# A change to a kernel

A Trainium2 kernel in raw Bass. Each change is traced through the code before it is run; then its result is given, and at the end why.

## The inputs

From the reference program:

~~~python
kernel_name = 'mk_seq_postln_d1_jaxref_r4_ce3286'
_drawn_inputs = setup_inputs
def setup_inputs(seed: int=0):
    np.random.seed(seed)
    _w = jnp.asarray
    def _L0_attn_setup():
        import jax, jax.numpy as jnp
        import numpy as np
        NUM_HEADS = 16
        ENCODER_DIM = 256
        HEAD_DIM = ENCODER_DIM // NUM_HEADS
        BATCH, SEQ_LEN = (2, 512)
        def alibi_slopes(num_heads):
            x = (2.0 ** 8) ** (1.0 / num_heads)
            return jnp.asarray([1.0 / x ** (i + 1) for i in range(num_heads)], dtype=jnp.float32)
        key = jax.random.key(seed)
        ks = jax.random.split(key, 9)
        d = ENCODER_DIM
        s = 0.02
        return {'inputs': jax.random.normal(ks[0], (BATCH, SEQ_LEN, d), dtype=jnp.float32), 'Wq': jax.random.normal(ks[1], (d, d), dtype=jnp.float32) * s, 'bq': jax.random.normal(ks[2], (d,), dtype=jnp.float32) * s, 'Wk': jax.random.normal(ks[3], (d, d), dtype=jnp.float32) * s, 'bk': jax.random.normal(ks[4], (d,), dtype=jnp.float32) * s, 'Wv': jax.random.normal(ks[5], (d, d), dtype=jnp.float32) * s, 'bv': jax.random.normal(ks[6], (d,), dtype=jnp.float32) * s, 'Wo': jax.random.normal(ks[7], (d, d), dtype=jnp.float32) * s, 'bo': jax.random.normal(ks[8], (d,), dtype=jnp.float32) * s}
    _L0_attn_in = _L0_attn_setup()
    def _L0_ffn_setup():
        import jax, jax.numpy as jnp
        import numpy as np
        E = 8
        key = jax.random.key(seed)
        k0, k1, k2, k3 = jax.random.split(key, 4)
        B, S, H, F = (4, 1024, 256, 1024)
        x = jax.random.normal(k0, (B, S, H), jnp.float32)
        Wr = jax.random.normal(k1, (E, H), jnp.float32) * 0.02
        W1 = jax.random.normal(k2, (E, H, F), jnp.float32) * 0.02
        b1 = jnp.zeros((E, F), jnp.float32)
        W2 = jax.random.normal(k3, (E, F, H), jnp.float32) * 0.02
        b2 = jnp.zeros((E, H), jnp.float32)
        return {'x': x, 'Wr': Wr, 'W1': W1, 'b1': b1, 'W2': W2, 'b2': b2}
    _L0_ffn_in = _L0_ffn_setup()
    _d = {'L0_attn_inputs': _L0_attn_in['inputs'], 'L0_attn_Wq': _L0_attn_in['Wq'], 'L0_attn_bq': _L0_attn_in['bq'], 'L0_attn_Wk': _L0_attn_in['Wk'], 'L0_attn_bk': _L0_attn_in['bk'], 'L0_attn_Wv': _L0_attn_in['Wv'], 'L0_attn_bv': _L0_attn_in['bv'], 'L0_attn_Wo': _L0_attn_in['Wo'], 'L0_attn_bo': _L0_attn_in['bo'], 'L0_ffn_Wr': _L0_ffn_in['Wr'], 'L0_ffn_W1': _L0_ffn_in['W1'], 'L0_ffn_b1': _L0_ffn_in['b1'], 'L0_ffn_W2': _L0_ffn_in['W2'], 'L0_ffn_b2': _L0_ffn_in['b2']}
    _x0 = _d['L0_attn_inputs']
    _d['L0_attn_inputs'] = jax.random.normal(jax.random.fold_in(jax.random.key(seed), 1), (16, 512, 256), dtype=_x0.dtype)
    del _x0
    return _d
def setup_inputs(seed=0):
    import zlib
    import numpy as np
    out = dict(_drawn_inputs(seed))
    spreads = {'L0_ffn_b1': (0.0, 0.8), 'L0_ffn_b2': (0.0, 0.601)}
    factors = {'L0_attn_Wq': 8.0,
     'L0_attn_bq': 35.298,
     'L0_attn_Wk': 8.0,
     'L0_attn_bk': 64.0,
     'L0_attn_bv': 8.0,
     'L0_attn_bo': 2.939,
     'L0_ffn_Wr': 8.0,
     'L0_ffn_W1': 3.968,
     'L0_ffn_W2': 3.695}
    for name, (base, spread) in spreads.items():
        noise = np.random.default_rng([zlib.crc32(name.encode()), seed]).standard_normal(out[name].shape)
        drawn = base * np.exp(spread * noise) if base else spread * noise
        out[name] = jnp.asarray(drawn.astype(out[name].dtype))
    for name, factor in factors.items():
        out[name] = (out[name] * factor).astype(out[name].dtype)
    return out
~~~

## The kernel

This version passes the check below. Parts that the changes do not touch are left out, as marked.

~~~python
from contextlib import ExitStack
import concourse.bass as bass
from concourse import mybir
F32 = mybir.dt.float32
F32R = mybir.dt.float32r
ALU = mybir.AluOpType
ACT = mybir.ActivationFunctionType
AX_X = mybir.AxisListType.X
P = 128
BATCH, SEQ, DIM = 16, 512, 256
HEADS, HEAD_DIM = 16, 16
TILES = SEQ // P
CH = DIM // P
GROUPS = HEADS // 4
EXPERTS, HIDDEN = 8, 1024
HC = HIDDEN // P
EPS = 1e-5
QSCALE = HEAD_DIM ** -0.5
HALF = 64
PAIRS = HEADS // 2
Q_HIGH, Q_LOW = (0, 2), (2, 1)
K_HIGH, K_LOW = (1, 2), (0, 1)
ROW_BIAS = 3 * HEAD_DIM
ROW_MAX = ROW_BIAS + 2
ROWS_MAX = ROW_MAX
ROWS_EXP = ROW_MAX + 2
LOADS = 12 * 16
M_LOADS = 4 * 16
STEPS = 64
USES = ((3, "v", 0), (11, "v", 1), (15, "nm", 1), (19, "proj", 0), (27, "proj", 1), (35, "proj", 2), (39, "nm", 0),
        (43, "proj", 3), (51, "wo", 0), (59, "wo", 1))
LATE = ("proj", "wo")
SPLIT_AT = {11: 0, 14: 1}
INVERT_AT = {8: 0, 10: 1, 18: 2, 22: 3}
CTX_HIGH_AT = 37
CTX_LOW_AT = {40: 0, 46: 1}
LN_AT = {54: 0, 62: 1}
NORM_AT = {5: 0, 7: 1}
KEPT = 2
MOVES = 5 * 16
PRESENT = {"proj": (-2, 13), "v": (-1, 14), ("nm", 0): (-1, 14), ("nm", 1): (0, 15),
           "wo": (1, 16)}
FIRST, LAST = -2, BATCH
def within(s, lo, hi):
    return lo <= s <= hi
def uses_of(s):
    return [(u, kind, i) for u, kind, i in USES if within(s, *PRESENT[(kind, i) if kind == "nm" else kind])]
def used(s, kind, i):
    order = [(k, j) for _, k, j in uses_of(s)]
    here = order.index((kind, i)) + 1
    return sum(len(uses_of(r)) for r in range(FIRST, s)) + here
class Linear:
    def __init__(self, pair, step, start):
        self.pair, self.step, self.start = pair, step, start
    def __add__(self, n):
        return Linear(self.pair, self.step, self.start + n)
    def __sub__(self, n):
        return self + -n
    def __mul__(self, n):
        return Linear(self.pair, self.step * n, self.start * n)
def count(x):
    return x.pair * x.step + x.start if isinstance(x, Linear) else x
def wait(eng, semaphore, x):
    if isinstance(x, Linear) or x > 0:
        eng.wait_ge(semaphore, count(x))
def attention(nc, io, y1, q_parts_dram, k_parts_dram, rows_dram, inv_dram):
    with ExitStack() as ctx:
        def sb(name, shape, dt=F32):
            return ctx.enter_context(nc.sbuf_tensor(name, shape, dt))
        def ps(name, shape):
            return ctx.enter_context(nc.psum_tensor(name, shape, F32))
        def sem(name):
            return ctx.enter_context(nc.semaphore(name))
        ident = sb("ident", [P, P])
        w_hi = sb("w_hi", [P, 4, CH, DIM], F32R)
        w_lo = sb("w_lo", [P, 4, CH, DIM], F32R)
        b_qk = sb("b_qk", [P, 2, CH])
        bv = sb("bv", [P, CH])
        bo = sb("bo", [P, DIM])
        xt = sb("xt", [P, CH, SEQ])
        xt_hi = sb("xt_hi", [P, CH, SEQ], F32R)
        xt_lo = sb("xt_lo", [P, CH, SEQ], F32R)
        parts = [sb(f"{n}_parts", [P, 2, CH, SEQ], F32R) for n in "qk"]
        qs = [sb(f"qs{i}", [P, PAIRS, SEQ], F32R) for i in range(2)]
        ks = [sb(f"ks{i}", [P, PAIRS, SEQ], F32R) for i in range(2)]
        vals = [sb(f"vals{i}", [P, TILES, HEADS, 32]) for i in range(2)]
        mx = sb("mx", [P, CH, TILES, 8])
        m_parts = [sb(f"m_parts{f}", [8, 2, SEQ], F32R) for f in range(CH)]
        probs = sb("probs", [P, 8, SEQ])
        ctx_t = sb("ctx_t", [P, KEPT, SEQ])
        ctx_rows = sb("ctx_rows", [P, CH, SEQ])
        sums = sb("sums", [HEADS, SEQ])
        inv = sb("inv", [HEADS, SEQ])
        inv_wide = sb("inv_wide", [P, CH, SEQ])
        ct_hi = sb("ct_hi", [P, CH, SEQ], F32R)
        ct_lo = sb("ct_lo", [P, CH, SEQ], F32R)
        x_res = sb("x_res", [P, TILES, DIM])
        res = sb("res", [P, TILES, DIM])
        stats = sb("stats", [P, TILES, 6])
        moments = sb("moments", [P, TILES, 2])
        rstd = sb("rstd", [P, TILES])
        power = sb("power", [P, TILES])
        normed = sb("normed", [P, TILES, DIM])
        ps_exp = [ps(f"ps_exp{i}", [P, SEQ]) for i in range(2)]
        ps_pv = ps("ps_pv", [P, SEQ])
        ps_max = [ps(f"ps_max{i}", [P, 2, SEQ]) for i in range(2)]
        ps_side = ps("ps_side", [P, SEQ])
        ident_in = sem("ident_in")
        const_in = sem("const_in")
        weight_in = sem("weight_in")
        rows_in = sem("rows_in")
        rows_set = sem("rows_set")
        weight_hi = sem("weight_hi")
        weight_lo = sem("weight_lo")
        cleared = sem("cleared")
        bv_wide = sem("bv_wide")
        bo_full = sem("bo_full")
        bo_ready = sem("bo_ready")
        x_in = sem("x_in")
        xres_in = sem("xres_in")
        xres_ready = sem("xres_ready")
# ... lines 122 to 125 left out
        part_high = sem("part_high")
        ct_high = sem("ct_high")
        nm_high = sem("nm_high")
        ct_low = sem("ct_low")
        ctx_moved = [sem(f"ctx_moved{i}") for i in range(KEPT)]
        inv_done = sem("inv_done")
        inv_saved = sem("inv_saved")
        inv_landed = sem("inv_landed")
        ctx_scaled = sem("ctx_scaled")
        saved = [[sem(f"{n}{f}_saved") for f in range(CH)] for n in "qk"]
        landed = [sem(f"landed{f}") for f in range(CH)]
        max_full = sem("max_full")
        max_read = sem("max_read")
        m_landed = [sem(f"m_landed{f}") for f in range(CH)]
        exp_full = sem("exp_full")
        exp_done = sem("exp_done")
        pv_done = sem("pv_done")
# ... lines 143 to 155 left out
        w_raw = [probs[:, i, :].rearrange("p (c n) -> p c n", c=CH) for i in range(4)]
        bv_cols = inv_wide[:, 0, 0:DIM].rearrange("p (c m) -> p c m", c=CH)
        block = ctx.enter_context(nc.Block())
        def slots(eng, slot):
            for s in range(FIRST, LAST + 2):
                slot(s, s % 2)
        def has_a(s):
            return within(s, -2, BATCH - 3)
        def has_m(s):
            return within(s, -1, BATCH - 2)
        def has_e(s):
            return within(s, 0, BATCH - 1)
        def has_w(s):
            return within(s, 1, BATCH)
        def uses_at(s, u):
            return [(kind, i) for at, kind, i in uses_of(s) if at == u]
        @block.sync
        def _(sync):
# ... lines 174 to 185 left out
            for i in range(2):
                for odd in range(2):
                    row = HALF * odd + ROW_BIAS
                    sync.dma_start(qs[i][row:row + 2].bitcast(F32), rows_dram[2:4, odd]).then_inc(rows_set, 16)
                    sync.dma_start(ks[i][row:row + 4].bitcast(F32), rows_dram[:, odd]).then_inc(rows_set, 16)
            def save(s, f, k):
                a = s + 2
                wait(sync, landed[f], a * LOADS)
                for dram in ((q_parts_dram, k_parts_dram)[k],):
                    for part in range(2):
                        if part == 0:
                            sync.wait_ge(part_high, a * 4 + 2 * f + k + 1)
                        else:
                            sync.wait_ge(side_read, used(s, "proj", 2 * f + k))
                        sync.dma_start(dram[part, 8 * f:8 * f + 8], parts[k][:, part, f, :].bitcast(F32)).then_inc(saved[k][f], 16)
            def load(a, e, f):
                for k, dram, stack, blocks in ((0, q_parts_dram, qs, (Q_HIGH, Q_LOW)), (1, k_parts_dram, ks, (K_HIGH, K_LOW))):
                    sync.wait_ge(saved[k][f], a * 32 + 32)
                    for part in range(2):
                        first, times = blocks[part]
                        for odd in range(2):
                            for again in range(times):
                                row = HALF * odd + (first + again) * HEAD_DIM
                                sync.dma_start(
                                    stack[e][row:row + HEAD_DIM, 4 * f:4 * f + 4, :].bitcast(F32),
                                    dram[part, 8 * f:8 * f + 8].rearrange("(c t) r n -> t r c n", t=2)[odd]
                                    ).then_inc(landed[f], 16)
            def maxima(s, e, f):
                sync.wait_ge(side_read, used(s, "nm", f))
                for odd in range(2):
                    for part in range(2):
                        row = HALF * odd + ROW_MAX + part
                        sync.dma_start(qs[e][row:row + 1, 4 * f:4 * f + 4, :].bitcast(F32),
                                       m_parts[f][4 * odd:4 * odd + 4, part:part + 1, :].bitcast(F32)).then_inc(m_landed[f], 16)
            def move(b, g):
                sync.wait_ge(ctx_kept, b * GROUPS + g + 1)
                wait(sync, ct_low, b * 2)
                for j in range(4):
                    row = (4 * g + j) * HEAD_DIM % P
                    sync.dma_start(ctx_rows[row:row + HEAD_DIM, g // 2, :],
                                   ctx_t[32 * j:32 * j + HEAD_DIM, g % KEPT, :]).then_inc(ctx_moved[g % KEPT], 16)
                sync.dma_start(sums[4 * g:4 * g + 4, :], ctx_t[HEAD_DIM:P:32, g % KEPT, :]).then_inc(ctx_moved[g % KEPT], 16)
            def widen(b):
                sync.wait_ge(inv_done, b * 4 + 4)
                sync.dma_start(inv_dram, inv[:]).then_inc(inv_saved, 16)
                sync.wait_ge(inv_saved, b * 16 + 16)
                for c in range(CH):
                    sync.dma_start(inv_wide[:, c, :], inv_dram[8 * c:8 * c + 8].rearrange("h (a n) -> h a n", a=1).to_broadcast([8, HEAD_DIM, SEQ])
                                   ).then_inc(inv_landed, 16)
            def slot(s, e):
                if has_w(s):
                    if s > 1:
                        sync.wait_ge(side_read, used(s - 1, "wo", 1))
                    sync.dma_start(x_res[:], x_view[s - 1]).then_inc(xres_in, 16)
                    move(s - 1, GROUPS - 1)
                if has_m(s):
                    wait(sync, exp_full, s * STEPS)
                    load(s + 1, 1 - e, 1)
                if has_w(s - 1):
                    sync.wait_ge(ln_done, s * 2 - 2)
                    sync.dma_start(y_view[s - 2], normed[:]).then_inc(y_saved, 16)
                if has_w(s):
                    widen(s - 1)
                if has_e(s):
                    maxima(s, e, 1)
                if has_a(s):
                    sync.wait_ge(xt_low, s * 2 + 6)
                    if s + 3 < BATCH:
                        sync.dma_start(xt[:], xt_view[s + 3]).then_inc(x_in, 16)
                    save(s, 0, 0)
                if has_e(s):
                    move(s, 0)
                if has_a(s):
                    save(s, 0, 1)
                if has_e(s):
                    move(s, 1)
                if has_a(s):
                    wait(sync, exp_full, s * STEPS + STEPS // 2)
                    load(s + 2, e, 0)
                if has_m(s):
                    maxima(s, 1 - e, 0)
                if has_e(s):
                    move(s, 2)
                if has_a(s):
                    save(s, 1, 0)
                    save(s, 1, 1)
            slots(sync, slot)
            sync.wait_ge(y_saved, BATCH * 16)
        @block.tensor
        def _(pe):
            pe.wait_ge(ident_in, 16)
            def three_products(out, pairs):
                n = len(pairs)
                for i, (l_hi, l_lo, r_hi, r_lo) in enumerate(pairs):
                    nc.tensor.matmul(out, l_hi, r_hi, start=i == 0, stop=False)
                    nc.tensor.matmul(out, l_hi, r_lo, start=False, stop=False)
                    last = nc.tensor.matmul(out, l_lo, r_hi, start=False, stop=i == n - 1)
                return last
            def scores_for_exp(b, e, u):
                tick, j = u // 4, u % 4
                head, kt = 4 * (tick // 4) + j, tick % 4
                c, low = head // 2, HALF * (head % 2)
                if u % (STEPS // 2) == 0:
                    pe.wait_ge(m_landed[u // (STEPS // 2)], b * M_LOADS + M_LOADS)
                wait(pe, exp_done, b * STEPS + u - 1)
                nc.tensor.matmul(ps_exp[u % 2][:], ks[e][low:low + ROWS_EXP, c, kt * P:(kt + 1) * P],
                                 qs[e][low:low + ROWS_EXP, c, :], start=True, stop=True).then_inc(exp_full, 1)
            def probs_times_values(b, e, tick):
                g, kt = tick // 4, tick % 4
                if kt == 0:
                    wait(pe, ctx_kept, b * GROUPS + g)
                pe.wait_ge(exp_done, b * STEPS + 4 * tick + 4)
                for j in range(4):
                    last = nc.tensor.matmul(ps_pv[32 * j:32 * j + 32, :], vals[e][:, kt, 4 * g + j, :],
                                            probs[:, 4 * (tick % 2) + j, :], start=kt == 0, stop=kt == 3)
                last.then_inc(pv_done, 1)
            def scores_for_max(a, e, n):
                c, qt = n // TILES, n % TILES
                if n % 16 == 0:
                    pe.wait_ge(landed[n // 16], a * LOADS + LOADS)
                wait(pe, max_read, a * 32 + n - 1)
                for odd in (1, 0):
                    low = HALF * odd
                    last = nc.tensor.matmul(ps_max[n % 2][:, odd, :], qs[e][low:low + ROWS_MAX, c, qt * P:(qt + 1) * P],
                                            ks[e][low:low + ROWS_MAX, c, :], start=True, stop=True)
                last.then_inc(max_full, 1)
            def fill(kind, i, s):
                wait(pe, side_read, used(s, kind, i) - 1)
                if kind == "proj":
                    if s == FIRST and i == 0:
# ... lines 316 to 326 left out
                if kind == "wo":
                    pe.wait_ge(ct_low, s * 2)
                    for h in range(2):
                        t = slice((2 * i + h) * P, (2 * i + h + 1) * P)
                        last = three_products(ps_side[:, h * DIM:(h + 1) * DIM], [
                            (ct_hi[:, c, t], ct_lo[:, c, t], w_hi[:, 3, c], w_lo[:, 3, c]) for c in range(CH)])
                if kind == "nm":
                    pe.wait_ge(max_read, (s if i else s + 1) * 32 + 16 + 16 * i)
# ... lines 335 to 337 left out
            def values_bias():
                pe.wait_ge(bv_wide, CH)
                pe.wait_ge(weight_in, 16 * 4)
                for c in range(CH):
                    last = nc.tensor.matmul(ps_pv[:, 0:DIM], bv_cols[:, c], w_raw[3][:, c], start=c == 0, stop=c == CH - 1)
                last.then_inc(bo_full, 1)
            def slot(s, e):
# ... lines 345 to 347 left out
                if s == 0:
                    pe.wait_ge(bo_ready, 1)
                    pe.wait_ge(cleared, 4)
                for u in range(STEPS):
                    if has_e(s):
                        scores_for_exp(s, e, u)
                    if u % 4 == 1:
                        if u > 1 and has_e(s):
                            probs_times_values(s, e, u // 4 - 1)
                        if u == 1 and has_w(s):
                            probs_times_values(s - 1, 1 - e, 15)
                    if u % 2 == 0 and has_m(s):
                        scores_for_max(s + 1, 1 - e, u // 2)
                    for kind, i in uses_at(s, u):
                        fill(kind, i, s)
            slots(pe, slot)
        @block.scalar
        def _(act):
            act.wait_ge(const_in, 16 * 7)
            act.wait_ge(weight_hi, 5)
            def exponential(b, e, u):
                tick = u // 4
                if u % 4 == 0:
                    wait(act, pv_done, b * 16 + tick - 1)
                act.wait_ge(exp_full, b * STEPS + u + 1)
                nc.scalar.activation(probs[:, u % 8, :], ps_exp[u % 2][:], ACT.Exp).then_inc(exp_done, 1)
            def keep_context(b, s, g):
                act.wait_ge(pv_done, b * 16 + 4 * g + 4)
                wait(act, ctx_moved[g % KEPT], (b * GROUPS + g) // KEPT * MOVES)
                nc.scalar.activation(ctx_t[:, g % KEPT, :], ps_pv[:], ACT.Copy).then_inc(ctx_kept, 1)
            def context_high(s):
                act.wait_ge(ctx_scaled, s)
                if s > 1:
                    act.wait_ge(side_full, used(s - 1, "wo", 1))
                nc.scalar.activation(ct_hi[:], ctx_rows[:], ACT.Copy).then_inc(ct_high, 1)
            def input_high(i, s):
                if i == 0:
                    act.wait_ge(x_in, s * 16 + 48)
                    if has_m(s):
                        act.wait_ge(side_full, used(s, "v", 1))
                nc.scalar.activation(xt_hi[:, i], xt[:, i], ACT.Copy).then_inc(xt_high, 1)
            def read(kind, i, s, e):
                act.wait_ge(side_full, used(s, kind, i))
                if kind == "proj":
                    k, f = i % 2, i // 2
                    wait(act, saved[k][f], s * 32 + 64)
                    nc.scalar.activation(parts[k][:, 0, f, :], ps_side[:], ACT.Identity,
                                         bias=b_qk[:, k, f:f + 1]).then_inc(part_high, 1)
                if kind == "v":
                    if i == 0:
                        wait(act, pv_done, s * 16)
                    nc.scalar.activation(vals[1 - e][:, 2 * i:2 * i + 2, :, 0:HEAD_DIM],
                                         ps_side[:].rearrange("p (t h d) -> p t h d", t=2, h=HEADS), ACT.Copy).then_inc(side_read, 1)
                if kind == "nm":
                    wait(act, m_landed[i], (s if i else s + 1) * M_LOADS)
                    nc.scalar.activation(m_parts[i][:, 0, :], ps_side[0:8, :], ACT.Copy, scale=-1.0).then_inc(nm_high, 1)
            def slot(s, e):
                if s == -1:
                    act.wait_ge(cleared, 4)
                for u in range(STEPS):
                    if has_e(s):
                        exponential(s, e, u)
                        if u % 16 == 2 and u > 16:
                            keep_context(s, s, u // 16 - 1)
                    if u == 2 and has_w(s):
                        keep_context(s - 1, s, GROUPS - 1)
                    for kind, i in uses_at(s, u):
                        if kind in ("proj", "v", "nm"):
                            read(kind, i, s, e)
                    if u == CTX_HIGH_AT and has_w(s):
                        context_high(s)
                    if u in SPLIT_AT and has_a(s):
                        input_high(SPLIT_AT[u], s)
            slots(act, slot)
        @block.vector
        def _(dve):
# ... lines 424 to 426 left out
            for i in range(2):
                nc.vector.memset(vals[i][:, :, :, HEAD_DIM:HEAD_DIM + 1], 1.0).then_inc(cleared, 1)
            dve.wait_ge(weight_in, 16 * 4)
            for i in range(4):
                scale = QSCALE if i == 0 else 1.0
                nc.vector.tensor_scalar(w_hi[:, i], w_raw[i], scale, None, ALU.mult).then_inc(weight_hi, 1)
                dve.wait_ge(weight_hi, i + 1)
                nc.vector.scalar_tensor_tensor(out=w_lo[:, i], in0=w_raw[i], scalar=scale, in1=w_hi[:, i].bitcast(F32),
                                               op0=ALU.mult, op1=ALU.subtract).then_inc(weight_lo, 1)
            dve.wait_ge(const_in, 16 * 7)
            nc.vector.tensor_scalar(b_qk[:, 0], b_qk[:, 0], QSCALE, None, ALU.mult).then_inc(weight_hi, 1)
            for c in range(CH):
                nc.vector.tensor_copy(bv_cols[:, c], bv[:, c:c + 1].to_broadcast([P, P])).then_inc(bv_wide, 1)
            dve.wait_ge(weight_hi, 5)
            def row_max(a, n):
                c, qt = n // TILES, n % TILES
                dve.wait_ge(max_full, a * 32 + n + 1)
                nc.vector.tensor_reduce(mx[:, c // 4, qt, :].rearrange("p (o c) -> p o c", o=2)[:, :, c % 4:c % 4 + 1],
                                        ps_max[n % 2][:], AX_X, ALU.max).then_inc(max_read, 1)
            def read(kind, i, s, e):
                if kind == "proj":
                    k, f = i % 2, i // 2
                    dve.wait_ge(part_high, s * 4 + 8 + i + 1)
                    nc.vector.scalar_tensor_tensor(out=parts[k][:, 1, f, :], in0=ps_side[:], scalar=b_qk[:, k, f:f + 1],
                                                   in1=parts[k][:, 0, f, :].bitcast(F32), op0=ALU.add, op1=ALU.subtract).then_inc(side_read, 1)
                if kind == "wo":
                    dve.wait_ge(side_full, used(s, kind, i))
                    if i == 0:
                        dve.wait_ge(xres_ready, s)
                        wait(dve, ln_done, (s - 1) * 2)
                    nc.vector.tensor_tensor(res[:, 2 * i:2 * i + 2, :], ps_side[:].rearrange("p (t d) -> p t d", t=2),
                                            x_res[:, 2 * i:2 * i + 2, :], ALU.add).then_inc(side_read, 1)
                if kind == "nm":
                    b = s if i else s + 1
                    dve.wait_ge(nm_high, s * 2 + 1 + (1 if i else 2))
                    nc.vector.scalar_tensor_tensor(out=m_parts[i][:, 1, :], in0=ps_side[0:8, :], scalar=-1.0, in1=m_parts[i][:, 0, :].bitcast(F32),
                                                   op0=ALU.mult, op1=ALU.subtract).then_inc(side_read, 1)
            def invert(i, s):
                if i == 0:
                    for r in range(KEPT):
                        dve.wait_ge(ctx_moved[r], s * GROUPS // KEPT * MOVES)
                    wait(dve, inv_saved, (s - 1) * 16)
                q = slice(i * P, (i + 1) * P)
                nc.vector.reciprocal(inv[:, q], sums[:, q]).then_inc(inv_done, 1)
            def context_low(i, s):
                dve.wait_ge(ct_high, s)
                nc.vector.tensor_tensor(ct_lo[:, i], ctx_rows[:, i], ct_hi[:, i].bitcast(F32), ALU.subtract).then_inc(ct_low, 1)
            def input_low(i, s):
                dve.wait_ge(xt_high, s * 2 + 4 + i + 1)
                nc.vector.tensor_tensor(xt_lo[:, i], xt[:, i], xt_hi[:, i].bitcast(F32), ALU.subtract).then_inc(xt_low, 1)
            def statistics(i, s):
                w = s - 1
                dve.wait_ge(side_read, used(s, "wo", i))
                for t in (2 * i, 2 * i + 1):
                    nc.vector.bn_stats(stats[:, t, :], res[:, t, :]).then_inc(ln_stats, 1)
                for t in (2 * i, 2 * i + 1):
                    dve.wait_ge(ln_stats, w * TILES + t + 1)
                    dve.sem_inc(dve_through)
                    nc.vector.bn_aggr(moments[:, t, :], stats[:, t, :]).then_inc(ln_moments, 1)
            def normalise(i, s):
                w = s - 1
                if i == 0:
                    dve.wait_ge(ln_rstd, w * 2 + 2)
                    wait(dve, y_saved, w * 16)
                for t in (2 * i, 2 * i + 1):
                    last = nc.vector.tensor_scalar(normed[:, t, :], res[:, t, :], moments[:, t, 0:1], rstd[:, t:t + 1],
                                                   ALU.subtract, ALU.mult)
                last.then_inc(ln_done, 1)
            def slot(s, e):
                if s == -1:
                    dve.wait_ge(bo_full, 1)
                    nc.vector.tensor_tensor(bo[:], ps_pv[:, 0:DIM], bo[:], ALU.add).then_inc(bo_ready, 1)
                for u in range(STEPS):
                    if u % 2 == 0 and has_m(s):
                        row_max(s + 1, u // 2)
                    for kind, i in uses_at(s, u - 1):
                        if kind in LATE:
                            read(kind, i, s, e)
                    for kind, i in uses_at(s, u):
                        if kind not in LATE and kind != "v":
                            read(kind, i, s, e)
                    if u in INVERT_AT and has_w(s):
                        invert(INVERT_AT[u], s)
                    if u in CTX_LOW_AT and has_w(s):
                        context_low(CTX_LOW_AT[u], s)
                    if u in NORM_AT and has_w(s - 1):
                        normalise(NORM_AT[u], s - 1)
                    if u - 1 in SPLIT_AT and has_a(s):
                        input_low(SPLIT_AT[u - 1], s)
                    if u in LN_AT and has_w(s):
                        statistics(LN_AT[u], s)
            slots(dve, slot)
        @block.gpsimd
        def _(pool):
            nc.gpsimd.memset(power[:], -0.5).then_inc(power_set, 1)
            pool.wait_ge(bo_ready, 1)
            pool.wait_ge(power_set, 1)
            def slot(s, e):
                if not has_w(s):
                    return
                w = s - 1
                pool.wait_ge(xres_in, w * 16 + 16)
                nc.gpsimd.tensor_tensor(x_res[:], x_res[:], bo[:].rearrange("p (a d) -> p a d", a=1).to_broadcast([P, TILES, DIM]),
                                        ALU.add).then_inc(xres_ready, 1)
                pool.wait_ge(inv_landed, w * 32 + 32)
                nc.gpsimd.tensor_tensor(ctx_rows[:], ctx_rows[:], inv_wide[:], ALU.mult).then_inc(ctx_scaled, 1)
                pool.wait_ge(ln_moments, w * TILES + TILES)
                pool.sem_inc(pool_through)
                nc.gpsimd.tensor_scalar(rstd[:].rearrange("p (t a) -> p t a", a=1), moments[:, :, 1:2], EPS, None, ALU.add).then_inc(ln_rstd, 1)
                pool.wait_ge(ln_rstd, w * 2 + 1)
                nc.gpsimd.tensor_tensor(rstd[:], rstd[:], power[:], ALU.pow).then_inc(ln_rstd, 1)
            slots(pool, slot)
SECOND_BEHIND = ((2,), (), (3,), (4,), (), (5,), (), (6, 7))
EPILOGUE_BEHIND = (3, 5, 7)
def feed_forward(nc, io, y1, out):
    with ExitStack() as ctx:
        def sb(name, shape, dt=F32):
            return ctx.enter_context(nc.sbuf_tensor(name, shape, dt))
        def ps(name, shape):
            return ctx.enter_context(nc.psum_tensor(name, shape, F32))
        def sem(name):
            return ctx.enter_context(nc.semaphore(name))
        ident = sb("f_ident", [P, P])
        w1_raw = sb("w1_raw", [P, CH, HIDDEN])
        w2_raw = sb("w2_raw", [P, HC, DIM])
        w1_hi = sb("w1_hi", [P, CH, HIDDEN], F32R)
        w1_lo = sb("w1_lo", [P, CH, HIDDEN], F32R)
        w2_hi = sb("w2_hi", [P, HC, DIM], F32R)
        w2_lo = sb("w2_lo", [P, HC, DIM], F32R)
        wr_raw = sb("wr_raw", [EXPERTS, DIM])
        wr = sb("wr", [P, CH, 2, EXPERTS], F32R)
        b1_raw = sb("b1_raw", [HC, P])
        b1 = sb("b1", [P, HC])
        b2 = sb("b2", [P, DIM])
        y_turn = [sb(f"rows_to_turn{i}", [P, TILES, DIM]) for i in range(2)]
# ... lines 562 to 571 left out
        total = sb("total", [P, TILES])
        inv = sb("f_inv", [P, TILES])
        gate = [sb(f"gate{i}", [P, TILES]) for i in range(2)]
        ffn = sb("ffn", [P, TILES, DIM])
# ... lines 576 to 626 left out
        def slots(eng, slot):
            slot(-1, 1, True, False)
            slot(0, 0, True, True)
            with eng.Fori(0, (BATCH - 2) // 2) as pair:
                slot(Linear(pair, 2, 1), 1, True, True)
                slot(Linear(pair, 2, 2), 0, True, True)
            slot(BATCH - 1, 1, False, True)
        @block.sync
        def _(sync):
# ... lines 636 to 643 left out
            def slot(s, e, has_n, has_f):
                if has_n:
                    if has_f:
                        wait(sync, gated, s * TILES)
                    sync.dma_start(y_res[1 - e][:], y_view[count(s + 1)]).then_inc(y_res_in[1 - e], 16)
                    sync.wait_ge(t_full, count(s * CH + 2 * CH))
                    sync.dma_start(y_turn[1 - e][:], y_view[count(s + 3) % BATCH]).then_inc(y_turn_in[1 - e], 16)
                if has_f and not (isinstance(s, int) and s == 0):
                    store(s - 1)
            def store(w):
                sync.wait_ge(ln_done, count(w + 1))
                sync.dma_start(out_view[count(w)], normed[:]).then_inc(out_saved, 16)
# ... lines 656 to 659 left out
        def _(pe):
# ... lines 661 to 667 left out
            def turn_rows(n, e, c):
                if c == 0:
                    pe.wait_ge(y_turn_in[1 - e], count(n * 8 + (16 - 8 * (1 - e))))
                wait(pe, t_read, n * 2 + c - 1)
                for t in range(TILES):
                    last = nc.tensor.transpose(ps_t[c][:, t * P:(t + 1) * P], y_turn[1 - e][:, t, c * P:(c + 1) * P], ident[:])
                last.then_inc(t_full, 1)
            def router(n, t):
                if t == 0:
                    pe.wait_ge(t_read, count(n * 2 + 2))
                    wait(pe, r_step, n * 6 - 5)
                    pe.wait_ge(wr_low, 1)
                ts = slice(t * P, (t + 1) * P)
                for c in range(CH):
                    nc.tensor.matmul(ps_r[:, t].rearrange("p k x -> p (k x)"), yt_hi[:, c, ts], wr[:, c].rearrange("p k x -> p (k x)"),
                                     start=c == 0, stop=False)
                    last = nc.tensor.matmul(ps_r[:, t, 0], yt_lo[:, c, ts], wr[:, c, 0], start=False, stop=c == CH - 1)
                if t == TILES - 1:
                    last.then_inc(r_full, 1)
            def first_product(n, i):
                wait(pe, f1_act, n * HC + i - 1)
                if i == 0:
                    pe.wait_ge(t_read, count(n * 2 + 2))
                    pe.wait_ge(w1_low, 1)
                k = 0
                for c in range(CH):
                    for l, r in ((w1_hi, yt_hi), (w1_hi, yt_lo), (w1_lo, yt_hi)):
                        last = nc.tensor.matmul(ps_1[i % 2][:], l[:, c, i * P:(i + 1) * P], r[:, c, :], start=k == 0, stop=k == 5)
                        k += 1
                last.then_inc(f1_full, 1)
            def second_product(s, e, i):
# ... lines 699 to 704 left out
                if i % 2 == 0:
                    wait(pe, f2_read, s * TILES + t - 1)
                for c in range(4 * (i % 2), 4 * (i % 2) + 4):
                    for l, r in ((h_hi, w2_hi), (h_hi, w2_lo), (h_lo, w2_hi)):
# ... lines 709 to 729 left out
        def _(act):
            act.wait_ge(w1_in, 16)
            nc.scalar.activation(w1_hi[:], w1_raw[:], ACT.Copy).then_inc(w1_high, 1)
            act.wait_ge(b1_ready, 1)
            def slot(s, e, has_n, has_f):
# ... lines 735 to 737 left out
                for c in range(CH):
                    act.wait_ge(t_full, count(n * 2 + c + 1))
                    nc.scalar.activation(yt_hi[:, c], ps_t[c][:], ACT.Copy).then_inc(t_high, 1)
                for i in range(HC):
                    act.wait_ge(f1_full, count(n * HC + i + 1))
                    wait(act, h_low[i % 2], n * 4 + i // 2 - 1)
                    nc.scalar.activation(act_out[:, i % 4, :], ps_1[i % 2][:], ACT.Gelu, bias=b1[:, i:i + 1]).then_inc(f1_act, 1)
                act.wait_ge(r_step, count(n * 6 + 3))
# ... lines 746 to 748 left out
        def _(dve):
# ... lines 750 to 754 left out
            dve.wait_ge(wr_high, 1)
            nc.vector.tensor_tensor(wr[:, :, 1], turned, wr[:, :, 0].bitcast(F32), ALU.subtract).then_inc(wr_low, 1)
            dve.wait_ge(w1_high, 1)
            nc.vector.tensor_tensor(w1_lo[:], w1_raw[:], w1_hi[:].bitcast(F32), ALU.subtract).then_inc(w1_low, 1)
            def column(x):
                return x.rearrange("p (t a) -> p t a", a=1)
            def epilogue(s, e, t):
# ... lines 762 to 765 left out
                dve.wait_ge(f2_read, count(s * TILES + t + 1))
                wait(dve, ln_done, s)
                if t == 0:
                    dve.wait_ge(y_res_in[e], count(s * 8 + (16 - 8 * e)))
                nc.vector.scalar_tensor_tensor(out=res[:, t, :], in0=ffn[:, t, :], scalar=gate[e][:, t:t + 1], in1=y_res[e][:, t, :],
                                               op0=ALU.mult, op1=ALU.add).then_inc(gated, 1)
                dve.wait_ge(gated, count(s * TILES + t + 1))
                nc.vector.bn_stats(stats[:, t, :], res[:, t, :]).then_inc(ln_stats, 1)
# ... lines 774 to 776 left out
            def normalise(w):
                if isinstance(w, int) and w < 0:
                    return
                wait(dve, out_saved, w * 16)
                for t in range(TILES):
                    last = nc.vector.tensor_scalar(normed[:, t, :], res[:, t, :], moments[:, t, 0:1], rstd[:, t:t + 1],
                                                   ALU.subtract, ALU.mult)
                last.then_inc(ln_done, 1)
            def gates(s, e):
                dve.wait_ge(r_exp, count(s + 1))
                nc.vector.tensor_reduce(column(total[:]), expd[:], AX_X, ALU.add).then_inc(r_step, 1)
                dve.wait_ge(r_step, count(s * 6 + 4))
                nc.vector.reciprocal(inv[:], total[:]).then_inc(r_step, 1)
                dve.wait_ge(r_step, count(s * 6 + 5))
                nc.vector.tensor_tensor(column(gate[e][:]), expd[:, :, last_expert:EXPERTS], column(inv[:]),
                                        ALU.mult).then_inc(r_step, 1)
                dve.wait_ge(r_step, count(s * 6 + 6))
            def slot(s, e, has_n, has_f):
                n = s + 1
                if has_n:
                    for c in range(CH):
                        dve.wait_ge(t_high, count(n * 2 + c + 1))
                        nc.vector.tensor_tensor(yt_lo[:, c], ps_t[c][:], yt_hi[:, c].bitcast(F32), ALU.subtract).then_inc(t_read, 1)
                if not has_f:
                    dve.wait_ge(w2_in, 16)
                    nc.vector.tensor_copy(w2_hi[:], w2_raw[:]).then_inc(w2_high, 1)
                if has_f:
                    wait(dve, ln_rstd, s * 2)
                    normalise(s - 1)
                    gates(s, e)
                    epilogue(s, e, 0)
                for i in range(HC):
                    if has_n:
                        dve.wait_ge(f1_act, count(n * HC + i + 1))
                        nc.vector.tensor_copy(h_hi[1 - e][:, i, :], act_out[:, i % 4, :]).then_inc(h_high, 1)
                        if i % 2:
                            dve.wait_ge(h_high, count(n * HC + i + 1))
                            nc.vector.tensor_tensor(h_lo[1 - e][:, i, :], act_out[:, i % 4, :], h_hi[1 - e][:, i, :].bitcast(F32),
                                                    ALU.subtract).then_inc(h_low[1], 1)
                    if has_n and i == HC - 1:
                        dve.wait_ge(r_full, count(n + 1))
# ... lines 818 to 822 left out
                        nc.vector.tensor_tensor(shifted[:], logits[:], column(top[:]).to_broadcast([P, TILES, EXPERTS]),
                                                ALU.subtract).then_inc(r_step, 1)
                    if has_f and i in EPILOGUE_BEHIND:
                        epilogue(s, e, EPILOGUE_BEHIND.index(i) + 1)
            slots(dve, slot)
            dve.wait_ge(ln_rstd, BATCH * 2)
            normalise(BATCH - 1)
        @block.gpsimd
        def _(pool):
            nc.gpsimd.memset(power[:], -0.5).then_inc(power_set, 1)
            pool.wait_ge(power_set, 1)
            pool.wait_ge(w2_high, 1)
            nc.gpsimd.tensor_tensor(w2_lo[:], w2_raw[:], w2_hi[:].bitcast(F32), ALU.subtract).then_inc(w2_low, 1)
            def slot(s, e, has_n, has_f):
                n = s + 1
                if has_n:
                    for i in range(0, HC, 2):
                        pool.wait_ge(h_high, count(n * HC + i + 1))
                        nc.gpsimd.tensor_tensor(h_lo[1 - e][:, i, :], act_out[:, i % 4, :], h_hi[1 - e][:, i, :].bitcast(F32),
                                                ALU.subtract).then_inc(h_low[0], 1)
                if has_f:
                    pool.wait_ge(ln_moments, count(s * TILES + TILES))
                    pool.sem_inc(pool_through)
                    nc.gpsimd.tensor_scalar(rstd[:].rearrange("p (t a) -> p t a", a=1), moments[:, :, 1:2], EPS, None, ALU.add).then_inc(ln_rstd, 1)
                    pool.wait_ge(ln_rstd, count(s * 2 + 1))
                    nc.gpsimd.tensor_tensor(rstd[:], rstd[:], power[:], ALU.pow).then_inc(ln_rstd, 1)
            slots(pool, slot)
def build(nc, io, out):
    y1 = nc.dram_tensor("attn_out", [BATCH, SEQ, DIM], F32, kind="Internal").ap()
    q_parts = nc.dram_tensor("q_parts_dram", [2, HEADS, HEAD_DIM, SEQ], F32, kind="Internal").ap()
    k_parts = nc.dram_tensor("k_parts_dram", [2, HEADS, HEAD_DIM, SEQ], F32, kind="Internal").ap()
    rows = nc.dram_tensor("rows_dram", [4, 2, PAIRS, SEQ], F32, kind="Internal").ap()
    inv = nc.dram_tensor("inv_dram", [HEADS, SEQ], F32, kind="Internal").ap()
    attention(nc, io, y1, q_parts, k_parts, rows, inv)
    feed_forward(nc, io, y1, out)
_INS = ['L0_attn_inputs', 'L0_attn_Wq', 'L0_attn_bq', 'L0_attn_Wk', 'L0_attn_bk', 'L0_attn_Wv', 'L0_attn_bv',
        'L0_attn_Wo', 'L0_attn_bo', 'L0_ffn_Wr', 'L0_ffn_W1', 'L0_ffn_b1', 'L0_ffn_W2', 'L0_ffn_b2']
def constants():
    import numpy as np
    base = (2.0 ** 8) ** (1.0 / HEADS)
    slopes = np.asarray([1.0 / base ** (i + 1) for i in range(HEADS)], np.float32)
    bias = slopes[:, None] * np.arange(SEQ, dtype=np.float32)[None, :]
    upper = bias.view(np.uint32) & np.uint32(0xFFFFF000)
    ones = np.ones_like(bias)
    parts = np.stack([upper.view(np.float32), bias - upper.view(np.float32), ones, ones])
    rows = np.ascontiguousarray(parts.reshape(4, PAIRS, 2, SEQ).transpose(0, 2, 1, 3))
    return {"identity": np.eye(P, dtype=np.float32), "rows": rows}
def kernel(**inputs):
# ... lines 871 to 877 left out
    for name, a in [(n, inputs[n]) for n in _INS] + [("inputs_turned", turned)] + list(constants().items()):
        a = np.ascontiguousarray(a)
        arrays[f"in_{name}"] = a
        io[name] = nc.dram_tensor(f"in_{name}", a.shape, mybir.dt.from_np(a.dtype), kind="ExternalInput").ap()
    out = nc.dram_tensor("out", (BATCH, SEQ, DIM), F32, kind="ExternalOutput").ap()
# ... lines 883 to 886 left out
~~~

## The check

Each version is built for the chip and then run in the instruction-level simulator with its race detector on. The run must end, and the outputs must be finite and agree with the reference within bounds. A version can fail by a data race, a semaphore race, a deadlock, NaN or inf, wrong values, a read of memory that it has not written, or a refusal by the build. The simulator fills memory that was never written with NaN and refuses most reads of bytes that still belong to an earlier tile. The race detector takes semaphore waits and drains, with what follows from them, as order. Queue order serves between TensorE's matmuls and transposes, except in the row-tile case below; on another engine it does not order a compute instruction's write after an earlier compute instruction's read, whatever the distance. It also counts as data races, when nothing orders them, two engines on one PSUM bank and 32-partition quadrant, reads included; two matmuls from different row tiles of one tiling mode into one bank and quadrant; and two Pool instructions in which different Q7 cores both read or both write the same 16 partitions, the cores being counted from each operand's start partition. A wait on an engine's compute instruction covers its earlier compute instructions. Most reads of SBUF or PSUM bytes last written under another tensor's name are refused, padding included.

## Change 1, to the kernel above

~~~diff
--- before.py
+++ after.py
@@ -88,7 +88,7 @@
         m_parts = [sb(f"m_parts{f}", [8, 2, SEQ], F32R) for f in range(CH)]
         probs = sb("probs", [P, 8, SEQ])
         ctx_t = sb("ctx_t", [P, KEPT, SEQ])
-        ctx_rows = sb("ctx_rows", [P, CH, SEQ])
+        ctx_rows = [sb(f"ctx_rows{i}", [P, CH, SEQ]) for i in range(2)]
         sums = sb("sums", [HEADS, SEQ])
         inv = sb("inv", [HEADS, SEQ])
         inv_wide = sb("inv_wide", [P, CH, SEQ])
@@ -219,10 +219,10 @@
                                        m_parts[f][4 * odd:4 * odd + 4, part:part + 1, :].bitcast(F32)).then_inc(m_landed[f], 16)
             def move(b, g):
                 sync.wait_ge(ctx_kept, b * GROUPS + g + 1)
-                wait(sync, ct_low, b * 2)
+                wait(sync, ct_low, (b - 1) * 2)
                 for j in range(4):
                     row = (4 * g + j) * HEAD_DIM % P
-                    sync.dma_start(ctx_rows[row:row + HEAD_DIM, g // 2, :],
+                    sync.dma_start(ctx_rows[b % 2][row:row + HEAD_DIM, g // 2, :],
                                    ctx_t[32 * j:32 * j + HEAD_DIM, g % KEPT, :]).then_inc(ctx_moved[g % KEPT], 16)
                 sync.dma_start(sums[4 * g:4 * g + 4, :], ctx_t[HEAD_DIM:P:32, g % KEPT, :]).then_inc(ctx_moved[g % KEPT], 16)
             def widen(b):
@@ -244,31 +244,31 @@
                 if has_w(s - 1):
                     sync.wait_ge(ln_done, s * 2 - 2)
                     sync.dma_start(y_view[s - 2], normed[:]).then_inc(y_saved, 16)
-                if has_w(s):
-                    widen(s - 1)
-                if has_e(s):
-                    maxima(s, e, 1)
                 if has_a(s):
                     sync.wait_ge(xt_low, s * 2 + 6)
                     if s + 3 < BATCH:
                         sync.dma_start(xt[:], xt_view[s + 3]).then_inc(x_in, 16)
-                    save(s, 0, 0)
                 if has_e(s):
+                    maxima(s, e, 1)
                     move(s, 0)
                 if has_a(s):
+                    save(s, 0, 0)
+                if has_w(s):
+                    widen(s - 1)
+                if has_a(s):
                     save(s, 0, 1)
+                    wait(sync, exp_full, s * STEPS + STEPS // 2)
+                    load(s + 2, e, 0)
                 if has_e(s):
                     move(s, 1)
                 if has_a(s):
-                    wait(sync, exp_full, s * STEPS + STEPS // 2)
-                    load(s + 2, e, 0)
+                    save(s, 1, 0)
                 if has_m(s):
                     maxima(s, 1 - e, 0)
+                if has_a(s):
+                    save(s, 1, 1)
                 if has_e(s):
                     move(s, 2)
-                if has_a(s):
-                    save(s, 1, 0)
-                    save(s, 1, 1)
             slots(sync, slot)
             sync.wait_ge(y_saved, BATCH * 16)
         @block.tensor
@@ -379,7 +379,7 @@
                 act.wait_ge(ctx_scaled, s)
                 if s > 1:
                     act.wait_ge(side_full, used(s - 1, "wo", 1))
-                nc.scalar.activation(ct_hi[:], ctx_rows[:], ACT.Copy).then_inc(ct_high, 1)
+                nc.scalar.activation(ct_hi[:], ctx_rows[1 - s % 2][:], ACT.Copy).then_inc(ct_high, 1)
             def input_high(i, s):
                 if i == 0:
                     act.wait_ge(x_in, s * 16 + 48)
@@ -470,7 +470,7 @@
                 nc.vector.reciprocal(inv[:, q], sums[:, q]).then_inc(inv_done, 1)
             def context_low(i, s):
                 dve.wait_ge(ct_high, s)
-                nc.vector.tensor_tensor(ct_lo[:, i], ctx_rows[:, i], ct_hi[:, i].bitcast(F32), ALU.subtract).then_inc(ct_low, 1)
+                nc.vector.tensor_tensor(ct_lo[:, i], ctx_rows[1 - s % 2][:, i], ct_hi[:, i].bitcast(F32), ALU.subtract).then_inc(ct_low, 1)
             def input_low(i, s):
                 dve.wait_ge(xt_high, s * 2 + 4 + i + 1)
                 nc.vector.tensor_tensor(xt_lo[:, i], xt[:, i], xt_hi[:, i].bitcast(F32), ALU.subtract).then_inc(xt_low, 1)
@@ -529,7 +529,7 @@
                 nc.gpsimd.tensor_tensor(x_res[:], x_res[:], bo[:].rearrange("p (a d) -> p a d", a=1).to_broadcast([P, TILES, DIM]),
                                         ALU.add).then_inc(xres_ready, 1)
                 pool.wait_ge(inv_landed, w * 32 + 32)
-                nc.gpsimd.tensor_tensor(ctx_rows[:], ctx_rows[:], inv_wide[:], ALU.mult).then_inc(ctx_scaled, 1)
+                nc.gpsimd.tensor_tensor(ctx_rows[w % 2][:], ctx_rows[w % 2][:], inv_wide[:], ALU.mult).then_inc(ctx_scaled, 1)
                 pool.wait_ge(ln_moments, w * TILES + TILES)
                 pool.sem_inc(pool_through)
                 nc.gpsimd.tensor_scalar(rstd[:].rearrange("p (t a) -> p t a", a=1), moments[:, :, 1:2], EPS, None, ALU.add).then_inc(ln_rstd, 1)
~~~

### Trace

1. The diff, in order.
   - Allocation: `ctx_rows` becomes two [P, CH, SEQ] F32 tensors, 4096 more bytes per partition.
   - `move`: the `ct_low` wait drops from `b * 2` to `(b - 1) * 2`, and the destination is `ctx_rows[b % 2]`. The `sums` DMA is unchanged.
   - Sync `slot`: `maxima(s, e, 1)` and `move(s, 0)` now precede `save(s, 0, 0)` and `widen(s - 1)`. `load(s + 2, e, 0)` precedes `move(s, 1)`. `save(s, 1, 0)` precedes `maxima(s, 1 - e, 0)`. `save(s, 1, 1)` precedes `move(s, 2)`.
   - ACT `context_high` and DVE `context_low` read `ctx_rows[1 - s % 2]`.
   - Pool scales `ctx_rows[w % 2]` in place.

2. Space. Large items in bytes: weights 16384, xt trio 12288, parts 16384, qs and ks 65536, vals 16384, m_parts 8192, probs 16384, ctx_t 4096, ctx_rows 8192, sums and inv 4096, inv_wide 4096, ct pair 8192, x_res, res and normed 12288. With ident, bo and the small ones the total is about 194488, or 190 KiB. The Trainium skill's SBUF page gives about 208 KiB usable, so this fits.

3. Indices. Batch b = s - 1 in a W slot. For s = 1, `1 - s % 2` = 0 and w % 2 = 0. For s = 2 both are 1; for s = 16 both are 1, with w = 15. Moves for batch b write `ctx_rows[b % 2]`. All 256 rows (128 in each of two chunks) come from g = 0..3 before `invert` passes, so every byte is written under its own name before Pool reads it. Operand shapes and engines stay as they were.

4. Does the weaker wait protect each half of `ctx_rows`? `move(2, 0)` writes half 0 after `ct_low` >= 2, which is both `context_low` calls of batch 0. Those waited `ct_high`, and that waited `ctx_scaled`. `move(15, 0)` waits 28, covering batches 0 to 13. Batches 0 and 1 have no earlier user of their half. That buffer is safe.

5. What else did the removed `ct_low >= b * 2` protect? It held `move(b, 0)` until the DVE had run `context_low` of batch b - 1, at u = 40 and 46 of slot b. The same `move` issues `sync.dma_start(sums[4 * g:4 * g + 4, :], ...)`, and `sums` is still one [HEADS, SEQ] tensor. Its reader is `nc.vector.reciprocal(inv[:, q], sums[:, q])` with `INVERT_AT = {8: 0, 10: 1, 18: 2, 22: 3}`: all 16 head rows, 128 columns at a time, for batch s - 1 in slot s. Can `move(s, 0)` overtake these reads?

6. The waits ahead of `move(s, 0)` in slot s = 1, from `xt_low` on:
   - `xt_low >= 8`: DVE `input_low` for this slot, at u = 12 and 15.
   - `side_read >= used(1, "nm", 1)`: DVE `read` at u = 15.
   - `ctx_kept >= 5`: ACT `keep_context(1, 1, 0)` at u = 18.
   - `ct_low`: `(1 - 1) * 2` = 0, no wait. For s = 2 it asks 2, from slot 1.

   The first two cover inverts 0 and 1 at u = 8 and 10, not inverts 2 and 3 at u = 18 and 22.

7. Could `ctx_kept` imply the later inverts? ACT at u = 18 follows `exp_full` 64 + 19 and `pv_done` 16 + 4. PE posts that `pv_done` at u = 17, tick 3. PE by then has issued `scores_for_max` n = 8 at u = 16, which waits `max_read` of batch 2 at 64 + 7, so row maxima 0 to 6, the last at DVE u = 12. The score for u = 18 precedes n = 9 in the PE loop, so it adds no later DVE step. PE fills through u = 15 wait on earlier side reads. ACT itself reaches the proj read only at u = 19. No chain reaches DVE u = 18 or 22.

8. Does a later sync wait close it? `widen(s - 1)` waits `inv_done >= b * 4 + 4`, which does cover all four inverts. Formerly it stood before `move(s, 0)`; now it stands after `move(s, 0)` and `save(s, 0, 0)`. Thus both the old guards are gone for g = 0. The DMA writes `sums[0:4, 0:512]` while the DVE may read `sums[0:16, 256:384]` and `[384:512]`: overlapping bytes on heads 0 to 3, unordered. `move(s, 1)` still follows `widen`, so g = 1 and g = 2 are ordered. The fault repeats for s = 1..15; s = 16 has no E work.

9. Reverse order: does `invert` wait for this new DMA? It waits only at i = 0, `ctx_moved[r] >= s * 160`, met by batches up to s - 1. `move(s, 0)` is issued after DVE u = 15, past that wait, so this semaphore has no mixed fill. The DMA and the two reciprocals simply have no edge either way.

10. `inv_wide` and `inv_dram`: does `widen` lose cover? `widen(b)` waits all four inverts of batch b, and those follow `context_low` of batch b - 1 on the DVE, hence Pool's read through `ctx_scaled`. Covered.

11. Does the new sync order stall? `move(s, 0)` needs ACT u = 18; `save(s, 0, 0)` needs DVE u = 20; `widen` needs DVE u = 22; `save(s, 0, 1)` needs u = 28; `load` needs PE u = 31. ACT first needs the widened inverse at u = 37, and PE needs m_landed[1] at u = 32, issued long before. `save(s, 1, 0)` needs u = 36, `maxima` u = 39, `save(s, 1, 1)` u = 44, `move(s, 2)` u = 50. `keep_context` at u = 34 and 50 asks for moves (s - 1, 3) and (s, 0), already issued. The order is monotone; no cycle appears. Parts of PE `fill` are left out and are not guessed at.

12. Forecast. The `ctx_rows` double buffer holds, but single `sums` loses its protection: `move(s, 0)` against the reciprocals of inverts 2 and 3, from slot 1 on. A detector of unordered accesses should report it whichever lands first; wrong values for heads 0 to 3 would be only a later symptom. A data race is expected.

Verdict before the run: it fails with a data race (chance of passing: 4 in 100).

### Result

The version failed with a data race.

~~~text
RaceCondition: Single-core race (core 0)
WRITE(sums) without proper synchronization with prior op READ(sums) which is DVE instruction #117, but this WRITE is only synchronized with DVE instructions through #114. The current op is SDMA packets on HWDGE queue of SP (qSPDynamicHW) engines 0,1,2,3 (#163 on engine 0).
Prior Instruction I-11401 : DVE Reciprocal out=[dt.float32@inv_set+256:[[512, 16], [1, 128]]] in=[dt.float32@sums_set+256:[[512, 16], [1, 128]]]  update:S[inv_done]++1
Current Instruction I-275 :  SP DMACopy out=[dt.float32@sums_set:[[512, 4], [1, 512]]] in=[dt.float32@ctx_t_set+16384:[[32768, 4], [1, 512]]] queue=qSPDynamicHW mode=Copy oob_is_err=True cce_op=AluOpType.bypass single_packet=False ant_dge_precooked=False  update:S[ctx_moved0]+=16
~~~

## Trying a fix

Step 8 of the trace found this. The DMA from `ctx_t_set+16384` into `sums_set` over 4 partitions is `move(s, 0)`; DVE #117, at column 256, is invert 2, beyond the synchronized #114. Giving `sums` two buffers, like `ctx_rows`, keeps the weaker `ct_low` wait and the new order.

~~~diff
--- before.py
+++ after.py
@@ -90,5 +90,5 @@
         ctx_t = sb("ctx_t", [P, KEPT, SEQ])
         ctx_rows = [sb(f"ctx_rows{i}", [P, CH, SEQ]) for i in range(2)]
-        sums = sb("sums", [HEADS, SEQ])
+        sums = [sb(f"sums{i}", [HEADS, SEQ]) for i in range(2)]
         inv = sb("inv", [HEADS, SEQ])
         inv_wide = sb("inv_wide", [P, CH, SEQ])
@@ -225,5 +225,5 @@
                     sync.dma_start(ctx_rows[b % 2][row:row + HEAD_DIM, g // 2, :],
                                    ctx_t[32 * j:32 * j + HEAD_DIM, g % KEPT, :]).then_inc(ctx_moved[g % KEPT], 16)
-                sync.dma_start(sums[4 * g:4 * g + 4, :], ctx_t[HEAD_DIM:P:32, g % KEPT, :]).then_inc(ctx_moved[g % KEPT], 16)
+                sync.dma_start(sums[b % 2][4 * g:4 * g + 4, :], ctx_t[HEAD_DIM:P:32, g % KEPT, :]).then_inc(ctx_moved[g % KEPT], 16)
             def widen(b):
                 sync.wait_ge(inv_done, b * 4 + 4)
@@ -468,5 +468,5 @@
                     wait(dve, inv_saved, (s - 1) * 16)
                 q = slice(i * P, (i + 1) * P)
-                nc.vector.reciprocal(inv[:, q], sums[:, q]).then_inc(inv_done, 1)
+                nc.vector.reciprocal(inv[:, q], sums[1 - s % 2][:, q]).then_inc(inv_done, 1)
             def context_low(i, s):
                 dve.wait_ge(ct_high, s)
~~~

Batch b writes `sums[b % 2]`; slot s inverts batch s - 1 from `sums[1 - s % 2]`. Reuse waits `ct_low >= (b - 1) * 2`, behind all four inverts of batch b - 2. Semaphore counts stay unchanged. The extra 2048 bytes bring the trace's total to about 196536, within 208 KiB. The moved `save`, `load`, `maxima` and `widen` calls could hide a second fault, but their printed waits show none, so a pass is likely. Chance of passing: 92 in 100.

The patched version passed the check.

The passing run confirms the patched version in the simulator; the patched version was not run on a chip. The patch cures the fault and keeps the `ctx_rows` pair, the weaker `ct_low` wait and the new sync order. It gives up 2048 bytes per partition. In `move`, a wait for `inv_done` >= `b * 4` before the `sums` DMA should also serve with one buffer, but it would hold that DMA behind the last reciprocal of batch b - 1 (not run). No hunk was tested alone.

## Why change 1 failed

The rule is the checker's: semaphore waits make order, and a write needs such order after an earlier read on another engine. In the passing kernel `widen(s - 1)`, with its `inv_done` wait, stood before `move(s, 0)`, and `ct_low >= b * 2` also covered the inverts. The Trainium skill's architecture page calls unsynchronised access to one memory a real hazard, so a chip could compute wrong denominators (not run).

The trace in hindsight. Steps 6 to 8 decided it, and they hold: they listed the waits before `move(s, 0)` from `xt_low` on, found DVE u = 15 as the limit, and showed that `widen` now comes too late. The space total of 194488 bytes, the 83 and 20 awaited at ACT u = 18, the 71 for `max_read`, and the span s = 1 to 15 all recount.

Step 11 leaned on PE `fill`, part of which is left out. The patched version keeps this sync order and the `ctx_rows` pair, and its pass settles in the simulator the doubts of steps 4, 10 and 11. No second fault showed.

To carry over. When a buffer is doubled and its guarding wait is relaxed by one batch, list every other access that the wait ordered: the other tensors that the same function writes, here `sums` beside `ctx_rows`, and what the queue issues after it. Check that each one is still covered, and do not count a wait that the same change moves behind the access on that queue.
